# A change to a kernel

A Trainium2 kernel in Tile for eight cores. Each change is traced through the code before it is run; then its result is given, and at the end why.

## The reference

~~~python
import numpy as np
import jax
import jax.numpy as jnp
def _softmax(x, axis=-1):
    return jax.nn.softmax(x, axis=axis)
def _gelu(x):
    return jax.nn.gelu(x, approximate=True)
def _silu(x):
    return jax.nn.silu(x)
def _sigmoid(x):
    return jax.nn.sigmoid(x)
def _layernorm(x, axis=-1, eps=1e-05):
    m = jnp.mean(x, axis=axis, keepdims=True)
    v = jnp.var(x, axis=axis, keepdims=True)
    return (x - m) / jnp.sqrt(v + eps)
def _scatter_add(tgt, idx, src, axis=0):
    return tgt.at[idx].add(src)
def _segment_sum(src, seg, n):
    return jax.ops.segment_sum(src, seg, n)
kernel_name = 'mk_adaln_d1_jaxref_r8_c58ec4'
def setup_float32(seed: int=0):
    np.random.seed(seed)
    _w = jnp.asarray
    def _L0_attn_setup():
        import jax, jax.numpy as jnp
        import numpy as np
        N_HEADS = 16
        HIDDEN = 128
        HEAD_DIM = 64
        BSZ = 4
        SEQ = 128
        SCALE = HEAD_DIM ** (-0.5)
        key = jax.random.key(0)
        k_x, k_q, k_k, k_v, k_o = jax.random.split(key, 5)
        s = HIDDEN ** (-0.5)
        return {'x': jax.random.normal(k_x, (BSZ, SEQ, HIDDEN), dtype=jnp.float32), 'wq': jax.random.normal(k_q, (N_HEADS * HEAD_DIM, HIDDEN), dtype=jnp.float32) * s, 'wk': jax.random.normal(k_k, (N_HEADS * HEAD_DIM, HIDDEN), dtype=jnp.float32) * s, 'wv': jax.random.normal(k_v, (N_HEADS * HEAD_DIM, HIDDEN), dtype=jnp.float32) * s, 'wo': jax.random.normal(k_o, (HIDDEN, N_HEADS * HEAD_DIM), dtype=jnp.float32) * s}
    _L0_attn_in = _L0_attn_setup()
    def _L0_ffn_setup():
        import jax, jax.numpy as jnp
        import numpy as np
        B, T, C = (2, 128, 128)
        H = 512
        E_R, E_S, K = (8, 2, 2)
        def _rmsnorm(x, g):
            eps = jnp.finfo(x.dtype).eps
            return x * jax.lax.rsqrt(jnp.mean(x * x, axis=-1, keepdims=True) + eps) * g
        def _experts_mlp(x, g, W1, b1, W2, b2):
            xn = _rmsnorm(x, g)
            h = jnp.einsum('btc,ech->bteh', xn, W1) + b1
            h = jax.nn.gelu(h, approximate=False)
            return jnp.einsum('bteh,ehc->btec', h, W2) + b2
        key = jax.random.key(0)
        ks = jax.random.split(key, 12)
        s = 0.02
        return {'u': jax.random.normal(ks[0], (B, T, C), dtype=jnp.float32), 'g_shared': jnp.ones((C,), jnp.float32), 'W1_s': jax.random.normal(ks[1], (E_S, C, H), jnp.float32) * s, 'b1_s': jax.random.normal(ks[2], (E_S, H), jnp.float32) * s, 'W2_s': jax.random.normal(ks[3], (E_S, H, C), jnp.float32) * s, 'b2_s': jax.random.normal(ks[4], (E_S, C), jnp.float32) * s, 'g_routed': jnp.ones((C,), jnp.float32), 'W1_r': jax.random.normal(ks[5], (E_R, C, H), jnp.float32) * s, 'b1_r': jax.random.normal(ks[6], (E_R, H), jnp.float32) * s, 'W2_r': jax.random.normal(ks[7], (E_R, H, C), jnp.float32) * s, 'b2_r': jax.random.normal(ks[8], (E_R, C), jnp.float32) * s, 'centroids': jax.random.normal(ks[9], (C, E_R), jnp.float32) * s}
    _L0_ffn_in = _L0_ffn_setup()
    _L0_c = _w((lambda *s: np.random.randn(*s).astype(np.float32) * 0.05)(8, 128))
    _L0_wmod = _w((lambda *s: np.random.randn(*s).astype(np.float32) * 0.05)(128, 6 * 128) * 128 ** (-0.5))
    _d = {'L0_attn_x': _L0_attn_in['x'], 'L0_attn_wq': _L0_attn_in['wq'], 'L0_attn_wk': _L0_attn_in['wk'], 'L0_attn_wv': _L0_attn_in['wv'], 'L0_attn_wo': _L0_attn_in['wo'], 'L0_ffn_g_shared': _L0_ffn_in['g_shared'], 'L0_ffn_W1_s': _L0_ffn_in['W1_s'], 'L0_ffn_b1_s': _L0_ffn_in['b1_s'], 'L0_ffn_W2_s': _L0_ffn_in['W2_s'], 'L0_ffn_b2_s': _L0_ffn_in['b2_s'], 'L0_ffn_g_routed': _L0_ffn_in['g_routed'], 'L0_ffn_W1_r': _L0_ffn_in['W1_r'], 'L0_ffn_b1_r': _L0_ffn_in['b1_r'], 'L0_ffn_W2_r': _L0_ffn_in['W2_r'], 'L0_ffn_b2_r': _L0_ffn_in['b2_r'], 'L0_ffn_centroids': _L0_ffn_in['centroids'], 'L0_c': _L0_c, 'L0_wmod': _L0_wmod}
    _x0 = _d['L0_attn_x']
    _d['L0_attn_x'] = jax.random.normal(jax.random.fold_in(jax.random.key(0), 1), (8, 512, 128), dtype=_x0.dtype)
    del _x0
    return _d
def reference_float32(L0_attn_x, L0_attn_wq, L0_attn_wk, L0_attn_wv, L0_attn_wo, L0_ffn_g_shared, L0_ffn_W1_s, L0_ffn_b1_s, L0_ffn_W2_s, L0_ffn_b2_s, L0_ffn_g_routed, L0_ffn_W1_r, L0_ffn_b1_r, L0_ffn_W2_r, L0_ffn_b2_r, L0_ffn_centroids, L0_c, L0_wmod):
    def _L0_attn_ref(x, wq, wk, wv, wo):
        import jax, jax.numpy as jnp
        import numpy as np
        N_HEADS = 16
        HIDDEN = 128
        HEAD_DIM = 64
        BSZ = 4
        SEQ = 128
        SCALE = HEAD_DIM ** (-0.5)
        bsz, seqlen, _ = x.shape
        xq = jnp.einsum('bsh,oh->bso', x, wq)
        xk = jnp.einsum('bsh,oh->bso', x, wk)
        xv = jnp.einsum('bsh,oh->bso', x, wv)
        xq = xq.reshape(bsz, N_HEADS, seqlen, HEAD_DIM)
        xk = xk.reshape(bsz, N_HEADS, seqlen, HEAD_DIM)
        xv = xv.reshape(bsz, N_HEADS, seqlen, HEAD_DIM)
        scores = jnp.einsum('bhid,bhjd->bhij', xq, xk) * SCALE
        scores = jax.nn.softmax(scores, axis=-1)
        out = jnp.einsum('bhij,bhjd->bhid', scores, xv)
        out = out.reshape(bsz, seqlen, N_HEADS * HEAD_DIM)
        return jnp.einsum('bso,ho->bsh', out, wo)
    def _L0_ffn_ref(u, g_shared, W1_s, b1_s, W2_s, b2_s, g_routed, W1_r, b1_r, W2_r, b2_r, centroids):
        import jax, jax.numpy as jnp
        import numpy as np
        B, T, C = (2, 128, 128)
        H = 512
        E_R, E_S, K = (8, 2, 2)
        def _rmsnorm(x, g):
            eps = jnp.finfo(x.dtype).eps
            return x * jax.lax.rsqrt(jnp.mean(x * x, axis=-1, keepdims=True) + eps) * g
        def _experts_mlp(x, g, W1, b1, W2, b2):
            xn = _rmsnorm(x, g)
            h = jnp.einsum('btc,ech->bteh', xn, W1) + b1
            h = jax.nn.gelu(h, approximate=False)
            return jnp.einsum('bteh,ehc->btec', h, W2) + b2
        h_s = _experts_mlp(u, g_shared, W1_s, b1_s, W2_s, b2_s).sum(axis=-2)
        scores = jax.nn.sigmoid(u @ centroids)
        gpk, i_topk = jax.lax.top_k(scores, K)
        gk = gpk / scores.sum(axis=-1, keepdims=True)
        routed_all = _experts_mlp(u, g_routed, W1_r, b1_r, W2_r, b2_r)
        routed_topk = jnp.take_along_axis(routed_all, i_topk[..., None], axis=2)
        h_r = (gk[..., None] * routed_topk).sum(axis=-2)
        return u + h_s + h_r
    x = L0_attn_x
    mod = (_silu(L0_c) @ L0_wmod).reshape(L0_c.shape[0], 6, 1, -1)
    sa, ca, ga, sb, cb, gb = (mod[:, 0], mod[:, 1], mod[:, 2], mod[:, 3], mod[:, 4], mod[:, 5])
    ga = (2 * (ga >= 0) - 1) * jnp.maximum(jnp.abs(ga), 0.25)
    gb = (2 * (gb >= 0) - 1) * jnp.maximum(jnp.abs(gb), 0.25)
    h = _layernorm(x, axis=-1) * (1 + ca) + sa
    x = x + ga * _L0_attn_ref(h, L0_attn_wq, L0_attn_wk, L0_attn_wv, L0_attn_wo)
    h = _layernorm(x, axis=-1) * (1 + cb) + sb
    x = x + gb * _L0_ffn_ref(h, L0_ffn_g_shared, L0_ffn_W1_s, L0_ffn_b1_s, L0_ffn_W2_s, L0_ffn_b2_s, L0_ffn_g_routed, L0_ffn_W1_r, L0_ffn_b1_r, L0_ffn_W2_r, L0_ffn_b2_r, L0_ffn_centroids)
    return x
_drawn_inputs = setup_float32
def setup_float32(seed=0):
    import zlib
    import numpy as np
    out = dict(_drawn_inputs(seed))
    spreads = {'L0_ffn_g_shared': (1.0, 0.6), 'L0_ffn_g_routed': (1.0, 0.6)}
    factors = {'L0_ffn_W1_s': 2.922,
     'L0_ffn_b1_s': 8.0,
     'L0_ffn_W2_s': 2.837,
     'L0_ffn_b2_s': 8.0,
     'L0_ffn_W1_r': 8.0,
     'L0_ffn_b1_r': 8.0,
     'L0_ffn_W2_r': 8.0,
     'L0_ffn_b2_r': 44.843,
     'L0_ffn_centroids': 8.0}
    for name, (base, spread) in spreads.items():
        noise = np.random.default_rng([zlib.crc32(name.encode()), seed]).standard_normal(out[name].shape)
        drawn = base * np.exp(spread * noise) if base else spread * noise
        out[name] = jnp.asarray(drawn.astype(out[name].dtype))
    for name, factor in factors.items():
        out[name] = (out[name] * factor).astype(out[name].dtype)
    return out
def setup_inputs():
    return {k: jnp.asarray(v).astype(jnp.bfloat16) for k, v in setup_float32(0).items()}
def reference(**inputs):
    out = reference_float32(**{k: v.astype(jnp.float32) for k, v in inputs.items()})
    return jax.tree.map(lambda v: v.astype(jnp.bfloat16), out)
~~~

## The kernel

This version passes the check below. Parts that the changes do not touch are left out, as marked.

~~~python
from contextlib import ExitStack
from concourse import mybir, bass
import concourse.tile as tile
from concourse.masks import make_identity
from concourse.replica_groups import CoreAddress, get_dma_mask_from_physical, logical_to_physical_core_id
AF = mybir.ActivationFunctionType
ALU = mybir.AluOpType
BF = mybir.dt.bfloat16
F32 = mybir.dt.float32
ET = mybir.EngineType
SHIFT = -40.0
PSUM = bass.MemoryType.PSUM
def input_shard_spec():
    b = ("core_a", "core_b", "hbm")
    return {"L0_attn_x": (b, None, None), "L0_c": (b, None)}
def bc(ap, shape):
    return ap.broadcast_to(shape)
def kernel(tc, ins, outs):
    nc = tc.nc
    out = outs[0]
    V, A, G, T = nc.vector, nc.scalar, nc.gpsimd, nc.tensor
    with ExitStack() as es:
        cp = es.enter_context(tc.tile_pool(name="const", bufs=1))
        wp = es.enter_context(tc.tile_pool(name="work", bufs=2))
        es.enter_context(tc.manual_schedule(engines={ET.PE, ET.Activation, ET.DVE, ET.Pool}))
        xin = ins["L0_attn_x"]
        X0 = cp.tile([128, 128], BF, name="X0")
        X1 = cp.tile([128, 3, 128], BF, name="X1")
        col = cp.tile([128, 3], BF, name="col")
        W3 = [cp.tile([128, 8, 128], BF, name=f"W{i}") for i in range(3)]
        wmA = cp.tile([128, 256], BF, name="wmA")
        wmB = cp.tile([128, 512], BF, name="wmB")
        wo = cp.tile([128, 1024], BF, name="wo")
        b1t = cp.tile([10, 512], BF, name="b1t")
        b2 = cp.tile([10, 128], BF, name="b2")
        cen = cp.tile([128, 8], BF, name="cen")
        W1 = cp.tile([128, 10, 512], BF, name="W1")
        W2 = cp.tile([128, 10, 4, 128], BF, name="W2")
        def xg(g):
            return X0[:] if g == 0 else X1[:, g - 1, :]
        def qkv(i, k):
            return dict(out=W3[i][:], in_=ins[k].rearrange("(b p) c -> p b c" if i == 2 else "(p b) c -> p b c", b=8))
        nc.sync.dma_start(out=X0[:], in_=xin[0].rearrange("(h q p) c -> q h p c", h=2, q=4)[0])
        nc.scalar.dma_start(out=col[:, 0:1], in_=ins["L0_c"].rearrange("a c -> c a"))
        G.dma_start(out=wmA[:], in_=ins["L0_wmod"][:, 0:256])
# ... lines 46 to 48 left out
        for hf in range(2):
            nc.sync.dma_start(out=X1[64 * hf:64 * hf + 64], in_=xin[0, 256 * hf + 64:256 * hf + 256, :].rearrange("(g p) c -> p g c", p=64))
        nc.sync.dma_start(out=wmB[:], in_=ins["L0_wmod"][:, 256:768])
        nc.sync.dma_start(out=wo[:], in_=ins["L0_attn_wo"][:, :])
        nc.sync.dma_start(out=col[:, 1:2], in_=ins["L0_ffn_g_shared"][:].rearrange("(c a) -> c a", a=1))
        nc.sync.dma_start(out=col[:, 2:3], in_=ins["L0_ffn_g_routed"][:].rearrange("(c a) -> c a", a=1))
        nc.sync.dma_start(out=cen[:], in_=ins["L0_ffn_centroids"][:, :])
        nc.sync.dma_start(out=b1t[0:2, :], in_=ins["L0_ffn_b1_s"][:, :])
        nc.sync.dma_start(out=b1t[2:10, :], in_=ins["L0_ffn_b1_r"][:, :])
        nc.sync.dma_start(out=W1[:, 0:2], in_=ins["L0_ffn_W1_s"].rearrange("e c h -> c e h"))
        nc.sync.dma_start(out=W1[:, 2:10], in_=ins["L0_ffn_W1_r"].rearrange("e c h -> c e h"))
        nc.sync.dma_start(out=W2[:, 0:2], in_=ins["L0_ffn_W2_s"].rearrange("e (p k) c -> p e k c", k=4))
        nc.sync.dma_start(out=W2[:, 2:10], in_=ins["L0_ffn_W2_r"].rearrange("e (p k) c -> p e k c", k=4))
        nc.sync.dma_start(out=b2[0:8, :], in_=ins["L0_ffn_b2_r"][:, :])
        nc.sync.dma_start(out=b2[8:10, :], in_=ins["L0_ffn_b2_s"][:, :])
        b1k = cp.tile([128, 3, 128], BF, name="b1k")
        G.memset(b1k[:], 0.0)
        nc.sync.dma_start(out=b1k[0:4, 0, :], in_=ins["L0_ffn_b1_s"][0].rearrange("(p k) -> k p", k=4))
        for e in range(2):
            nc.sync.dma_start(out=b1k[0:4, e + 1, :], in_=ins["L0_ffn_b1_r"][e].rearrange("(p k) -> k p", k=4))
        A.preload_act_table_set("natural_log_exp_and_others")
        warm = cp.tile([128, 512], BF, name="warm")
        V.memset(warm[:], 0.0)
        idf = cp.tile([128, 128], F32, name="idf")
        make_identity(nc, idf[:])
        idb = cp.tile([128, 128], BF, name="idb")
        G.tensor_copy(idb[:], idf[:])
        mhalf = cp.tile([128, 3, 1], F32, name="mhalf")
        G.memset(mhalf[:], -0.5)
        ebase = cp.tile([128, 8], F32, name="ebase")
        G.memset(ebase[:], 2.718281828459045)
        hT, QT, KT, VA, OT = [], [], [], [], []
        for g in range(4):
            hT.append(cp.tile([128, 128], BF, name=f"hT{g}"))
            QT.append(cp.tile([128, 2, 16, 32], BF, name=f"QT{g}"))
            KT.append(cp.tile([128, 2, 16, 32], BF, name=f"KT{g}"))
            VA.append(cp.tile([128, 2, 2, 4, 65], BF, name=f"VA{g}"))
            OT.append(cp.tile([128, 8, 128], BF, name=f"OT{g}"))
            G.memset(VA[g][:, :, :, :, 64:65], 1.0)
        WT = [cp.tile([128, 1024], BF, name=f"WT{i}") for i in range(3)]
        WoT = cp.tile([128, 8, 128], BF, name="WoT")
        mrow = cp.tile([128, 4, 128], F32, name="mrow")
        gbb = cp.tile([128, 128], BF, name="gbb")
        saca = cp.tile([128, 2], F32, name="saca")
        b1T = cp.tile([128, 4, 10], F32, name="b1T")
        cenf = cp.tile([128, 8], F32, name="cenf")
        Rall = cp.tile([128, 8, 2, 4, 1], F32, name="Rall")
        xT = cp.tile([128, 512], BF, name="xT")
        lg = cp.tile([128, 4, 8], F32, name="lg")
        pw = cp.tile([128, 4, 8], F32, name="pw")
        nl = cp.tile([128, 4, 8], F32, name="nl")
        bounce = nc.dram_tensor("bounce", [512, 128], F32)
        base4 = cp.tile([128, 4, 128], F32, name="base4")
        bs4 = cp.tile([128, 4, 128], F32, name="bs4")
        psI = tc.tile_pool(name="psI", bufs=1, space=PSUM)
        pi_ = psI.__enter__()
        bk = [pi_.tile([128, 512], F32, name=f"bk{i}") for i in range(8)]
        def mt(shape, dt, name):
            return pm_.tile(shape, dt, tag="m", name=name)
        def small(name, n=1):
            return wp.tile([128, n], F32, tag=name, name=name)
        def rstd_pool(var, eps, tag):
            e, r = small(tag + "e"), small(tag + "r")
            G.tensor_scalar(e[:], var, eps, None, op0=ALU.add)
            G.tensor_tensor(r[:], e[:], mhalf[:, 0], op=ALU.pow)
            return r
        def rstd_act(var, eps, tag):
            e, r = small(tag + "e"), small(tag + "r")
            A.activation(e[:], var, AF.Ln, bias=eps)
            A.activation(r[:], e[:], AF.Exp, scale=-0.5)
            return r
        def stats(x, mv):
            st = small("bs6", 6)
            V.bn_stats(st[:], x)
            V.bn_aggr(mv, st[:])
        def ln1_t(g, xn):
            pt = mt([128, 128], BF, "pt")
            T.transpose(pt[:], xn[:], idb[:])
            return pt
        def ln1_b(g, pt):
            V.tensor_scalar(hT[g][:], pt[:], saca[:, 1:2], saca[:, 0:1], op0=ALU.mult, op1=ALU.add)
        def wtr(i, pa, pb):
            for b in range(8):
                T.transpose((pa if b < 5 else pb)[:, 128 * (b % 5):128 * (b % 5) + 128], W3[i][:, b, :], idb[:])
        def wev(i, pa, pb):
            for cp_, p, lo, n in ((V.tensor_copy, pa, 0, 5), (A.copy, pb, 5, 3)):
                cp_(WT[i][:].rearrange("h (c b q) -> h b c q", b=8, c=16)[:, lo:lo + n], p[:, 0:128 * n].rearrange("h (b c q) -> h b c q", b=n, c=16))
        def qkm(g, i, half, pq):
            for c in range(8):
                pos = 4 * (c % 2) + c // 2
                for hf in range(2):
                    T.matmul(pq[64 * hf:64 * hf + 64, 64 * pos:64 * pos + 64], lhsT=WT[i][:, 64 * (8 * half + c):64 * (8 * half + c) + 64],
                             rhs=hT[g][:, 64 * hf:64 * hf + 64], start=True, stop=True)
        def qkc(g, i, half, pq, copy, pp=slice(0, 2), lo=0, hi=8):
            copy((QT, KT)[i][g][:, pp, 8 * half + lo:8 * half + hi, :], pq[:].rearrange("p (c q t) -> p q c t", c=8, q=2)[:, pp, lo:hi, :])
        def qk(g, i, half, copy):
            pq = mt([128, 512], F32, "pq")
            qkm(g, i, half, pq)
            qkc(g, i, half, pq, copy)
        def vproj(g, hf, copy):
            wv = WT[2][:].rearrange("p (i j r) -> p i j r", i=2, j=4)
            pv = mt([128, 512], F32, "pv")
            for pp in range(2):
                for j in range(4):
                    T.matmul(pv[32 * j:32 * j + 32, 256 * pp:256 * pp + 256], lhsT=hT[g][:, 64 * hf + 32 * pp:64 * hf + 32 * pp + 32],
                             rhs=wv[:, :, j, :], start=True, stop=True, tile_position=(0, 32 * j))
            copy(VA[g][:, hf, :, :, 0:64], pv[:].rearrange("p (a b d) -> p a b d", a=2, b=4))
        VS = {}
        def vfull(g, hf, copy):
            if hf == 0:
                VS[g] = wp.tile([128, 16, 65], BF, tag="VS", name="VS")
# ... lines 160 to 164 left out
            if hf == 2:
                vb = nc.dram_tensor(f"vb{g}", [128, 1040], BF)
# ... lines 167 to 171 left out
        def S_(n):
            q, jb = n // 4, n % 4
            g, pp = q // 2, q % 2
            S = St[n] = ps_.tile([128, 2, 512], F32, tag="s", name="S")
            for hd in range(2):
                T.matmul(S[:, hd, :], lhsT=KT[g][64 * hd:64 * hd + 64, pp, 4 * jb:4 * jb + 4, :],
                         rhs=QT[g][64 * hd:64 * hd + 64, pp, :, :], start=True, stop=True)
        def E_(n):
            P = Pt[n] = wp.tile([128, 2, 512], BF, tag="P", name="P", bufs=6)
            A.activation(P[:], St.pop(n)[:], AF.Exp, scale=0.125, bias=SHIFT)
        def AV_(n):
            q, jb = n // 4, n % 4
            g, pp = q // 2, q % 2
            if jb == 0:
                Ot[q] = po_.tile([128, 2, 512], F32, tag="o", name="O")
            P = Pt.pop(n)
            O = Ot[q][:, :, 0:260].rearrange("p h (b d) -> p h b d", b=4)
            if n > 26 and jb < 3:
                T.matmul(Ot[q][:, 0, 260:512], lhsT=idb[:], rhs=warm[:, 0:252], start=(jb == 0), stop=False, skip_group_check=True)
            for hd in range(2):
                for ib in range(4):
                    T.matmul(O[:, hd, ib, :], lhsT=P[:, hd, 128 * ib:128 * ib + 128], rhs=VA[g][:, hd, pp, jb, :],
                             start=(jb == 0 and ib == 0 and not (n > 26 and hd == 0)), stop=(jb == 3 and ib == 3), skip_group_check=True)
            if jb == 3:
                norm(q)
        Ons = {}
        def norm(q):
            O = Ot.pop(q)[:, :, 0:260].rearrange("p h (b d) -> p h b d", b=4)
            V.reciprocal(Rall[:, q], O[:, :, :, 64:65])
            On = Ons[q] = wp.tile([128, 2, 4, 64], BF, tag="On", name="On", bufs=4)
            V.tensor_mul(On[:], O[:, :, :, 0:64], bc(Rall[:, q], [128, 2, 4, 64]))
        def otr(q):
            g, pp = q // 2, q % 2
            pT = mt([128, 2, 2, 128], BF, "pT")
            for hd in range(2):
                for i2 in range(2):
                    T.transpose(pT[:, hd, i2, :], Ons[q][:, hd, 2 * i2:2 * i2 + 2, :], idb[:])
            dst = OT[g][:].rearrange("p k (h q t) -> p h k q t", h=2, q=2)[:, :, :, pp, :]
            V.tensor_copy(dst, pT[:].rearrange("p h i (c t) -> p h (i c) t", c=4))
        st = [dict() for _ in range(4)]
        def post1(g):
            py = st[g]["py"] = mt([128, 128], F32, "py")
            T.matmul(py[:], lhsT=idb[:], rhs=xg(g), start=True, stop=False)
            for k in range(8):
                T.matmul(py[:], lhsT=OT[g][:, k, :], rhs=WoT[:, k, :], start=False, stop=(k == 7))
        def post2(g):
            py = st[g]["py"]
            mv = small("mv", 2)
            stats(py[:], mv[:])
            x1 = st[g]["x1"] = wp.tile([128, 128], F32, tag="x1", name="x1")
            V.tensor_copy(x1[:], py[:])
            r = rstd_pool(mv[:, 1:2], 1e-5, "b")
            u = st[g]["u"] = wp.tile([128, 128], F32, tag="u", name="u")
            G.tensor_scalar(u[:], x1[:], mv[:, 0:1], r[:], op0=ALU.subtract, op1=ALU.mult)
            G.tensor_mul(u[:], u[:], mrow[:, 2, :])
            G.tensor_add(u[:], u[:], mrow[:, 1, :])
        def msq(u, eps=0.0):
            junk = wp.tile([128, 128], F32, tag="junk", name="junk")
            ms = small("ms")
            V.tensor_tensor_reduce(junk[:], u[:], u[:], 1.0 / 128, eps, op0=ALU.mult, op1=ALU.add, accum_out=ms[:])
            return ms
        def post3(g):
            u = st[g]["u"]
            r2 = rstd_pool(msq(u)[:], 1.1920929e-07, "c")
            ur = st[g]["ur"] = wp.tile([128, 128], BF, tag="ur", name="ur")
            G.tensor_scalar(ur[:], u[:], r2[:], None, op0=ALU.mult)
        def post4(g, copy=V.tensor_copy):
            pt = mt([128, 128], BF, "ptu")
            T.transpose(pt[:], st[g]["ur"][:], idb[:])
            copy(xT[:].rearrange("c (h q t) -> c h q t", h=2, q=4)[:, :, g, :], pt[:].rearrange("c (h t) -> c h t", h=2))
        def post5(g):
            u, x1 = st[g]["u"], st[g]["x1"]
            pu = mt([128, 128], F32, "pu")
            T.transpose(pu[:], u[:], idf[:])
            uT = st[g]["uT"] = wp.tile([128, 128], F32, tag="uT", name="uT")
            V.tensor_copy(uT[:], pu[:])
            if g < 3:
                base(g)
        def post45(g):
            p = mt([128, 256], F32, "p45")
            pt, pu = p[:, 0:64].bitcast(BF), p[:, 128:256]
            T.transpose(pt, st[g]["ur"][:], idb[:])
            T.transpose(pu, st[g]["u"][:], idf[:])
            uT = st[g]["uT"] = wp.tile([128, 128], F32, tag="uT", name="uT")
            V.tensor_copy(xT[:].rearrange("c (h q t) -> c h q t", h=2, q=4)[:, :, g, :], pt.rearrange("c (h t) -> c h t", h=2))
            V.tensor_copy(uT[:], pu)
            base(g)
        def base(g):
            u, x1 = st[g]["u"], st[g]["x1"]
            G.tensor_mul(bs4[:, g], u[:], mrow[:, 3, :])
            G.tensor_add(bs4[:, g], bs4[:, g], x1[:])
        def rebase():
            for hf in range(2):
                nc.sync.dma_start(out=bounce[256 * hf:256 * hf + 256, :].rearrange("(q t) c -> t q c", q=4), in_=bs4[64 * hf:64 * hf + 64])
            nc.sync.dma_start(out=base4[:], in_=bounce[:, :].rearrange("(p t) c -> p t c", t=4))
        def post6(g):
            pl = mt([128, 8], F32, "pl")
            T.matmul(pl[:], lhsT=st[g]["uT"][:], rhs=cenf[:], start=True, stop=True)
            V.tensor_copy(lg[:, g, :], pl[:])
            V.tensor_scalar(nl[:, g, :], lg[:, g, :], -1.0, 87.0, op0=ALU.mult, op1=ALU.min)
            if g == 0:
                later.append(lambda: A.activation(pw[:, 0, :], nl[:, 0, :], AF.Exp))
        def pwr(g):
            G.tensor_tensor(pw[:, g, :], ebase[:], nl[:, g, :], op=ALU.pow)
        def chain1(g):
            py = st[g]["py"]
            mv = small("mv", 2)
            stats(py[:], mv[:])
            r = rstd_pool(mv[:, 1:2], 1e-5, "b")
            tt = wp.tile([128, 128], F32, tag="tt", name="tt")
            V.scalar_tensor_tensor(tt[:], in0=py[:], scalar=mv[:, 0:1], in1=mrow[:, 2, :], op0=ALU.subtract, op1=ALU.mult)
            x1 = st[g]["x1"] = wp.tile([128, 128], F32, tag="x1", name="x1")
            V.tensor_copy(x1[:], py[:])
            st[g]["tt"], st[g]["r"] = tt, r
        def chain2(g):
            u = st[g]["u"] = wp.tile([128, 128], F32, tag="u", name="u")
            V.scalar_tensor_tensor(u[:], in0=st[g]["tt"][:], scalar=st[g]["r"][:], in1=mrow[:, 1, :], op0=ALU.mult, op1=ALU.add)
            r2 = st[g]["r2"] = small("cr")
            G.tensor_tensor(r2[:], msq(u, 1.1920929e-07)[:], mhalf[:, 0], op=ALU.pow)
        def chain3(g):
            ur = st[g]["ur"] = wp.tile([128, 128], BF, tag="ur", name="ur")
            V.tensor_scalar(ur[:], st[g]["u"][:], st[g]["r2"][:], None, op0=ALU.mult)
        def warmup(k, n=512):
            for _ in range(k):
                T.matmul(bk[7][:, 0:n], lhsT=warm[:, 0:128], rhs=warm[:, 0:n], start=True, stop=True)
        warmup(7)
        mv0 = cp.tile([128, 2], F32, name="mv0")
# ... lines 299 to 302 left out
        shl = cp.tile([128, 2], BF, name="shl")
        V.tensor_scalar(cf[:], col[:, 0:1], -87.0, None, op0=ALU.max)
        A.activation(sl[:], cf[:], AF.Exp, scale=-1.0)
        xn0 = wp.tile([128, 128], BF, tag="xn0", name="xn0")
# ... lines 307 to 340 left out
        pm_ = es.enter_context(tc.tile_pool(name="psM", bufs=2, space=PSUM, reuse_waits="tile"))
        psO = tc.tile_pool(name="psO", bufs=1, space=PSUM, reuse_waits="tile", side="right")
        po_ = psO.__enter__()
        psS = tc.tile_pool(name="psS", bufs=2, space=PSUM, reuse_waits="tile")
        ps_ = psS.__enter__()
        def wvt():
            p2 = mt([128, 1024], BF, "pw2")
            for b in range(8):
                T.transpose(p2[:, 128 * b:128 * b + 128], W3[2][:, b, :], idb[:])
            V.tensor_copy(WT[2][:], p2[:])
# ... lines 351 to 353 left out
        bg = {n: [] for n in range(33)}
        mvs = cp.tile([128, 3, 2], F32, name="mvs")
        r13 = cp.tile([128, 3, 1], F32, name="r13")
        xns = [cp.tile([128, 128], BF, name=f"xn{g}") for g in range(1, 4)]
        def ln1_next(gs, E):
            for g in gs:
                stats(X1[:, g, :], mvs[:, g, :])
            r = r13[:, gs[0]:gs[-1] + 1]
            G.tensor_scalar(r, mvs[:, gs[0]:gs[-1] + 1, 1:2], 1e-5, None, op0=ALU.add)
            G.tensor_tensor(r, r, mhalf[:, 0:len(gs)], op=ALU.pow)
            return lambda: [E.tensor_scalar(xns[g][:], X1[:, g, :], mvs[:, g, 0:1], r13[:, g], op0=ALU.subtract, op1=ALU.mult) for g in gs]
        def late_const():
            prow = mt([128, 512], F32, "prow")
            for q in range(2):
                T.matmul(prow[:], lhsT=bc(shl[:, q:q + 1], [128, 128]), rhs=wmB[:], start=(q == 0), stop=(q == 1))
            return prow
        def late_sign():
            for k in (0, 3):
                m = mrow[:, k, :]
                ge = wp.tile([128, 128], F32, tag="ge", name="ge")
                lt = wp.tile([128, 128], F32, tag="lt", name="lt")
                hi = wp.tile([128, 128], F32, tag="hi", name="hi")
                lo = wp.tile([128, 128], F32, tag="lo", name="lo")
# ... lines 377 to 385 left out
        def late_b1():
            p = mt([128, 4, 10], BF, "pb1")
            for k in range(4):
                T.transpose(p[:, k, :], b1t[:].rearrange("e (p k) -> e k p", k=4)[:, k, :], idb[0:10, 0:10])
            V.tensor_copy(b1T[:], p[:])
            G.tensor_copy(cenf[:], cen[:])
        def w1s(e0, e1):
            V.tensor_scalar(W1[:, e0:e1], W1[:, e0:e1], col[:, 1 + (e0 >= 2):2 + (e0 >= 2)], None, op0=ALU.mult)
        def w2s(e):
            V.tensor_mul(W2[:, e], W2[:, e], bc(gbb[:].rearrange("p (a c) -> p a c", a=1), [128, 4, 128]))
        def w2p(e):
            G.tensor_mul(W2[:, e], W2[:, e], bc(gbb[:].rearrange("p (a c) -> p a c", a=1), [128, 4, 128]))
        def b2s():
            G.tensor_mul(b2[:], b2[:], gbb[0:10, :])
        def add(n, f, *a):
            bg[n].append(lambda: f(*a))
        def hTn(g):
            ln1_b(g, ln1_t(g, xns[g - 1]))
        def ga_wo(h):
            p = mt([128, 512], BF, "pwo")
            for k in range(4):
                T.transpose(p[:, 128 * k:128 * k + 128], wo[:, 512 * h + 128 * k:512 * h + 128 * k + 128], idb[:])
            V.tensor_mul(WoT[:, 4 * h:4 * h + 4], p[:].rearrange("p (k c) -> p k c", k=4), bc(mrow[:, 0:1, :], [128, 4, 128]))
        C = V.tensor_copy
        later = []
        def D(dst, src):
            later.append(lambda: A.copy(dst, src))
        ctx = {}
# ... lines 414 to 442 left out
        add(18, vfull, 3, 2, None)
        add(18, w1s, 0, 1)
        add(19, qk, 3, 0, 0, C)
        add(19, w1s, 2, 3)
        add(20, qk, 3, 0, 1, D)
        add(21, qk, 3, 1, 0, C)
        add(22, w1s, 3, 4)
        add(23, qk, 3, 1, 1, C)
        for q in range(7):
            bg[4 * q + 6 - (q == 5) + (q == 6) + (q == 0)].insert(0, lambda q=q: otr(q))
        for g, t in enumerate(((17, 18, 20, 21, 23, 27), (24, 25, 26, 27, 28, None), (26, 27, 28, 29, None, None))):
            add(t[0], post1, g)
            bg[t[1]].insert(0, lambda g=g: chain1(g))
            add(t[2], chain2, g)
            add(t[3], chain3, g)
            if t[4]:
                bg[t[4]].insert(len(bg[t[4]]) * (g == 0), lambda g=g: post45(g))
            if t[5]:
                add(t[5], post6, g)
# ... lines 462 to 474 left out
        for n in range(32):
# ... lines 476 to 484 left out
            for k in avs.get(n, []):
                AV_(k)
            for f in bg[n]:
                f()
        psS.__exit__(None, None, None)
        psH = es.enter_context(tc.tile_pool(name="psH", bufs=3, space=PSUM, reuse_waits="tile"))
        psX = es.enter_context(tc.tile_pool(name="psX", bufs=1, space=PSUM, reuse_waits="tile"))
        acc = cp.tile([128, 4, 128], F32, name="acc")
        G4 = cp.tile([128, 4, 10], F32, name="G4")
        gT = cp.tile([10, 512], F32, name="gT")
        gTb = cp.tile([10, 512], BF, name="gTb")
        GTs, Ys = {}, {}
        ORD = [0, 2, 3, 4, 5, 6, 7, 8, 9, 1]
        def up(i, lo=0, hi=256, rep=1):
            e, hb = ORD[i // 4], i % 4
            if i not in GTs:
                GTs[i] = wp.tile([128, 512], BF, tag="gl", name="gl", bufs=8)[:]
            n = hi - lo
            H = psH.tile([128, 2, n], F32, tag="h", name="H")
            for _ in range(rep):
                T.matmul(H[:], lhsT=W1[:, e, :].rearrange("c (p k) -> c k p", k=4)[:, hb, :],
                         rhs=xT[:].rearrange("c (h t) -> c h t", h=2)[:, :, lo:hi], start=True, stop=True)
            if n == 192:
                A.activation(GTs[i][:, 0:384].rearrange("p (q h t) -> p h q t", q=3, h=2), H[:].rearrange("p h (q t) -> p h q t", q=3), AF.Gelu, bias=b1T[:, hb, e:e + 1])
            else:
                A.activation(GTs[i].rearrange("p (h t) -> p h t", h=2)[:, :, lo:hi], H[:], AF.Gelu, bias=b1T[:, hb, e:e + 1])
        Ht, Yh = {}, {}
        def last_bias(k):
            H = Ht[k] = psH.tile([128, 4, 2, 64], F32, tag="h", name="H")
            T.matmul(H[:].rearrange("c k h t -> c k (h t)"), lhsT=b1k[:, k, :], rhs=bc(idb[:, 0:4].rearrange("p (k a) -> p k a", a=1), [128, 4, 128]),
                     start=True, stop=False, skip_group_check=True)
        def last_up(k):
            H = Ht[k]
            for hb in range(4):
                T.matmul(H[:, hb], lhsT=W1[:, ORD[k], :].rearrange("c (p k) -> c k p", k=4)[:, hb, :],
                         rhs=xT[:].rearrange("c (h t) -> c h t", h=2)[:, :, 192:256], start=False, stop=(hb == 3), skip_group_check=True)
            A.activation(G0[k][:, :, 384:512].rearrange("p k (h t) -> p k h t", h=2), H[:], AF.Gelu)
        def down_g(i, gs):
            k, hb = i // 4, i % 4
            if k not in Yh:
                Yh[k] = psX.tile([128, 4, 128], F32, name="Yx") if k == 2 else psY.tile([128, 4, 128], F32, tag="y", name="Y")
            for g in gs:
                T.matmul(Yh[k][:, g, :], lhsT=G0[k][:, hb, 128 * g:128 * g + 128], rhs=W2[:, ORD[k], hb, :],
                         start=(hb == 0 and g == 0), stop=(hb == 3 and g == 3), skip_group_check=True)
        def combine_g(k, gt):
            if k == 0:
                V.tensor_add(bs4[:], bs4[:], Yh[0][:])
                return
            for g in range(4):
                V.scalar_tensor_tensor(bs4[:, g], in0=Yh[k][:, g, :], scalar=gt[:, g, ORD[k] - 2:ORD[k] - 1], in1=bs4[:, g], op0=ALU.mult, op1=ALU.add)
        def down(i):
            k, hb = i // 4, i % 4
            e = ORD[k]
            if hb == 0:
                Ys[k] = mt([128, 4, 128], F32, "Ym") if k == 3 else psY.tile([128, 4, 128], F32, tag="y", name="Y")
            for t in range(4):
                T.matmul(Ys[k][:, t, :], lhsT=GTs[i].rearrange("h (p t) -> h t p", t=4)[:, t, :], rhs=W2[:, e, hb, :],
                         start=(hb == 0 and t == 0), stop=(hb == 3 and t == 3), skip_group_check=True)
        def router():
            sc = wp.tile([128, 4, 8], F32, tag="sc", name="sc")
            m8 = wp.tile([128, 4, 8], F32, tag="m8", name="m8")
            mk = wp.tile([128, 4, 8], F32, tag="mk", name="mk")
            sm = wp.tile([128, 4, 1], F32, tag="sm", name="sm")
            gt = wp.tile([128, 4, 10], F32, tag="gt", name="gt")
            V.memset(gt[:, :, 8:10], 1.0)
            for g in range(4):
                V.max(m8[:, g, :], lg[:, g, :])
            V.tensor_tensor(mk[:], lg[:], bc(m8[:, :, 1:2], [128, 4, 8]), op=ALU.is_ge)
            V.tensor_scalar(sc[:], pw[:], 1.0, None, op0=ALU.add)
            V.reciprocal(sc[:], sc[:])
            V.reduce_sum(sm[:], sc[:], axis=mybir.AxisListType.X)
            V.tensor_mul(mk[:], mk[:], sc[:])
            V.reciprocal(sm[:], sm[:])
            V.tensor_mul(gt[:, :, 0:8], mk[:], bc(sm[:], [128, 4, 8]))
            return gt
        def router1(gt):
            pg = mt([10, 4, 128], F32, "pg")
            for g in range(4):
                T.transpose(pg[:, g, :], gt[:, g, :], idf[:])
            V.tensor_copy(gT[:].rearrange("e (h q t) -> e q h t", h=2, q=4), pg[:].rearrange("e q (h t) -> e q h t", h=2))
            G.tensor_copy(gTb[:], gT[:])
        def router2():
            p4 = mt([128, 4, 10], F32, "p4")
            for t in range(4):
                T.transpose(p4[:, t, :], gT[:].rearrange("e (p t) -> e t p", t=4)[:, t, :], idf[0:10, 0:10])
            V.tensor_copy(G4[:], p4[:])
        def bias2():
            pb = mt([128, 4, 128], F32, "pb")
            for t in range(4):
                T.matmul(pb[:, t, :], lhsT=gTb[:].rearrange("e (p t) -> e t p", t=4)[:, t, :], rhs=b2[:], start=True, stop=True)
            V.tensor_add(acc[:], acc[:], pb[:])
        def combine(k, first=True):
            e = ORD[k]
            if first and k == 3:
                V.tensor_mul(acc[:], Ys[k][:], bc(G4[:, :, e - 2:e - 1], [128, 4, 128]))
                return
            for t in range(4):
                V.scalar_tensor_tensor(acc[:, t, :], in0=Ys[k][:, t, :], scalar=G4[:, t, e - 2:e - 1], in1=acc[:, t, :], op0=ALU.mult, op1=ALU.add)
        ones = cp.tile([128, 1], BF, name="ones")
        G.memset(ones[:], 1.0)
        okh = cp.tile([128, 64], BF, name="okh")
        okl = cp.tile([128, 64], BF, name="okl")
        cnt = cp.tile([1, 1], F32, name="cnt")
        flag = cp.tile([1, 1], mybir.dt.int32, name="flag")
        def guard0():
            R = Rall[:].rearrange("p q h b a -> p (q h b a)")
            G.tensor_scalar(okh[:], R, 1e25, None, op0=ALU.is_le)
            G.tensor_scalar(okl[:], R, 1e-30, None, op0=ALU.is_ge)
            G.tensor_mul(okh[:], okh[:], okl[:])
        def guard1():
            pk = guard["pk"] = mt([1, 64], F32, "pk")
            T.matmul(pk[:], lhsT=ones[:], rhs=okh[:], start=True, stop=True)
        def guard2():
            V.reduce_sum(cnt[:], guard["pk"][:], axis=mybir.AxisListType.X)
            V.tensor_scalar(flag[:], cnt[:], 8191.5, None, op0=ALU.is_lt)
        guard = {}
        NE = 12
        G0 = [cp.tile([128, 4, 512], BF, name=f"G0_{k}") for k in range(3)]
        for i in range(NE):
            GTs[i] = G0[i // 4][:, i % 4, :]
        AV_(31)
        A.preload_act_table_set("gelu_and_others")
        post4(2, A.copy)
        for i in range(3):
            up(i, 0, 192)
        otr(7)
        up(3, 0, 192)
        post5(2)
        pwr(1)
        up(4, 0, 192)
        post1(3)
        chain1(3)
        w1s(5, 6)
        psO.__exit__(None, None, None)
        psY = es.enter_context(tc.tile_pool(name="psY", bufs=2, space=PSUM, side="right", reuse_waits="tile"))
        for i in range(5, NE):
            up(i, 0, 192)
            if i == 5:
                chain2(3)
                post6(2)
            if i == 8:
                w1s(6, 7)
            down_g(i - 5, range(3))
        chain3(3)
        last_bias(0)
        down_g(NE - 5, range(3))
        post4(3)
        post5(3)
        pwr(2)
        last_bias(1)
        last_up(0)
        post6(3)
        pwr(3)
        base(3)
        last_bias(2)
        last_up(1)
        down_g(NE - 4, range(3))
        last_up(2)
        L = 3
        gt = router()
        guard0()
        for i in range(NE, 40 + L):
            if i < 40:
                up(i)
            if i == NE:
                for j in range(NE - 3, NE):
                    down_g(j, range(3))
            if i < NE + 3:
                for hb in range(4):
                    down_g(4 * (i - NE) + hb, (3,))
            else:
                down(i - L)
            k = (i - L) // 4
            if (i - L) % 4 == 1:
                if k + 2 < 10:
                    w2s(ORD[k + 2])
                if k + 4 < 10:
                    w1s(ORD[k + 4], ORD[k + 4] + 1)
            if i == NE + 4:
                router1(gt)
                combine_g(0, gt)
            if i == NE + 6:
                router2()
                combine_g(1, gt)
                combine(3)
            if i == NE + 7:
                combine_g(2, gt)
                rebase()
            if i == 33:
                guard1()
            if i == 36:
                guard2()
            if i == 30:
                bias2()
            if (i - L) % 4 == 3:
                if 3 < k < 9:
                    combine(k)
                if k == 6:
                    V.tensor_add(acc[:], acc[:], base4[:])
        OBf = cp.tile([128, 4, 128], BF, name="OBf")
        def final():
            V.tensor_add(OBf[:], Ys[9][:], acc[:])
        final()
        def exact_pair(q):
            g, pp = q // 2, q % 2
            On = Ons[q] = wp.tile([128, 2, 4, 64], BF, tag="On", name="On", bufs=4)
            mx, ls = small("mx", 8), small("ls", 8)
            def score(k):
                hs = slice(64 * (k // 4), 64 * (k // 4) + 64)
                S = psH.tile([128, 512], F32, tag="h", name="Sx")
                T.matmul(S[:], lhsT=QT[g][hs, pp, 4 * (k % 4):4 * (k % 4) + 4, :], rhs=KT[g][hs, pp, :, :], start=True, stop=True)
                return S
# ... lines 697 to 699 left out
            O = mt([128, 8, 64], F32, "Ox")
            for k in range(8):
                P = wp.tile([128, 512], BF, tag="Px", name="Px")
# ... lines 703 to 706 left out
                PT = wp.tile([128, 4, 128], BF, tag="PTx", name="PTx")
# ... lines 708 to 714 left out
        def exact():
            for g in range(4):
# ... lines 717 to 721 left out
                chain3(g)
                post4(g)
                post5(g)
                post6(g)
                if g > 0:
                    pwr(g)
                if g == 3:
                    base(g)
            for f in later:
                f()
            later.clear()
            rebase()
            gt = router()
            router1(gt)
            router2()
            GTs.clear()
            for k in range(10):
                for hb in range(4):
                    up(4 * k + hb)
                for hb in range(4):
                    down(4 * k + hb)
                if k == 0:
                    V.tensor_add(acc[:], Ys[0][:], base4[:])
                    bias2()
                elif k < 9:
# ... lines 747 to 751 left out
        NC = 4
        every = [cp.tile([128, 8, 512], BF, name=f"every{h}") for h in range(NC)]
# ... lines 754 to 772 left out
~~~

## The check

Each version is built for the chip and then run in the instruction-level simulator with its race detector on. The run must end, and the outputs must be finite and agree with the reference within bounds. A version can fail by a data race, a semaphore race, a deadlock, NaN or inf, wrong values, a read of memory that it has not written, or a refusal by the build. The simulator fills memory that was never written with NaN and refuses most reads of bytes that still belong to an earlier tile. Tile gives a tile its slot at its first write; tiles of one tag take their slots in the order in which the code first writes them, while other ready work may be reordered; a deadlock over slots is found when the kernel is built.

## Change 1, to the kernel above

~~~diff
--- before.py
+++ after.py
@@ -61,10 +61,10 @@
         nc.sync.dma_start(out=W2[:, 2:10], in_=ins["L0_ffn_W2_r"].rearrange("e (p k) c -> p e k c", k=4))
         nc.sync.dma_start(out=b2[0:8, :], in_=ins["L0_ffn_b2_r"][:, :])
         nc.sync.dma_start(out=b2[8:10, :], in_=ins["L0_ffn_b2_s"][:, :])
-        b1k = cp.tile([128, 3, 128], BF, name="b1k")
+        b1k = cp.tile([128, 4, 128], BF, name="b1k")
         G.memset(b1k[:], 0.0)
         nc.sync.dma_start(out=b1k[0:4, 0, :], in_=ins["L0_ffn_b1_s"][0].rearrange("(p k) -> k p", k=4))
-        for e in range(2):
+        for e in range(3):
             nc.sync.dma_start(out=b1k[0:4, e + 1, :], in_=ins["L0_ffn_b1_r"][e].rearrange("(p k) -> k p", k=4))
         A.preload_act_table_set("natural_log_exp_and_others")
         warm = cp.tile([128, 512], BF, name="warm")
@@ -97,8 +97,10 @@
         lg = cp.tile([128, 4, 8], F32, name="lg")
         pw = cp.tile([128, 4, 8], F32, name="pw")
         nl = cp.tile([128, 4, 8], F32, name="nl")
+        gbounce = nc.dram_tensor("gbounce", [512, 10], F32)
         bounce = nc.dram_tensor("bounce", [512, 128], F32)
         base4 = cp.tile([128, 4, 128], F32, name="base4")
+        hs4 = cp.tile([128, 4, 128], F32, name="hs4")
         bs4 = cp.tile([128, 4, 128], F32, name="bs4")
         psI = tc.tile_pool(name="psI", bufs=1, space=PSUM)
         pi_ = psI.__enter__()
@@ -200,12 +202,18 @@
             V.reciprocal(Rall[:, q], O[:, :, :, 64:65])
             On = Ons[q] = wp.tile([128, 2, 4, 64], BF, tag="On", name="On", bufs=4)
             V.tensor_mul(On[:], O[:, :, :, 0:64], bc(Rall[:, q], [128, 2, 4, 64]))
+        st7 = {}
         def otr(q):
-            g, pp = q // 2, q % 2
-            pT = mt([128, 2, 2, 128], BF, "pT")
+            otr_t(q)
+            otr_c(q)
+        def otr_t(q):
+            pT = st7["pT"] = mt([128, 2, 2, 128], BF, "pT")
             for hd in range(2):
                 for i2 in range(2):
                     T.transpose(pT[:, hd, i2, :], Ons[q][:, hd, 2 * i2:2 * i2 + 2, :], idb[:])
+        def otr_c(q):
+            g, pp = q // 2, q % 2
+            pT = st7["pT"]
             dst = OT[g][:].rearrange("p k (h q t) -> p h k q t", h=2, q=2)[:, :, :, pp, :]
             V.tensor_copy(dst, pT[:].rearrange("p h i (c t) -> p h (i c) t", c=4))
         st = [dict() for _ in range(4)]
@@ -247,7 +255,7 @@
             V.tensor_copy(uT[:], pu[:])
             if g < 3:
                 base(g)
-        def post45(g):
+        def post45(g, b=True):
             p = mt([128, 256], F32, "p45")
             pt, pu = p[:, 0:64].bitcast(BF), p[:, 128:256]
             T.transpose(pt, st[g]["ur"][:], idb[:])
@@ -255,14 +263,15 @@
             uT = st[g]["uT"] = wp.tile([128, 128], F32, tag="uT", name="uT")
             V.tensor_copy(xT[:].rearrange("c (h q t) -> c h q t", h=2, q=4)[:, :, g, :], pt.rearrange("c (h t) -> c h t", h=2))
             V.tensor_copy(uT[:], pu)
-            base(g)
+            if b:
+                base(g)
         def base(g):
             u, x1 = st[g]["u"], st[g]["x1"]
             G.tensor_mul(bs4[:, g], u[:], mrow[:, 3, :])
             G.tensor_add(bs4[:, g], bs4[:, g], x1[:])
-        def rebase():
+        def rebase(b):
             for hf in range(2):
-                nc.sync.dma_start(out=bounce[256 * hf:256 * hf + 256, :].rearrange("(q t) c -> t q c", q=4), in_=bs4[64 * hf:64 * hf + 64])
+                nc.sync.dma_start(out=bounce[256 * hf:256 * hf + 256, :].rearrange("(q t) c -> t q c", q=4), in_=b[64 * hf:64 * hf + 64])
             nc.sync.dma_start(out=base4[:], in_=bounce[:, :].rearrange("(p t) c -> p t c", t=4))
         def post6(g):
             pl = mt([128, 8], F32, "pl")
@@ -448,8 +457,8 @@
         add(21, qk, 3, 1, 0, C)
         add(22, w1s, 3, 4)
         add(23, qk, 3, 1, 1, C)
-        for q in range(7):
-            bg[4 * q + 6 - (q == 5) + (q == 6) + (q == 0)].insert(0, lambda q=q: otr(q))
+        for q in range(6):
+            bg[4 * q + 6 - (q == 5) + (q == 0)].insert(0, lambda q=q: otr(q))
         for g, t in enumerate(((17, 18, 20, 21, 23, 27), (24, 25, 26, 27, 28, None), (26, 27, 28, 29, None, None))):
             add(t[0], post1, g)
             bg[t[1]].insert(0, lambda g=g: chain1(g))
@@ -491,7 +500,6 @@
         psX = es.enter_context(tc.tile_pool(name="psX", bufs=1, space=PSUM, reuse_waits="tile"))
         acc = cp.tile([128, 4, 128], F32, name="acc")
         G4 = cp.tile([128, 4, 10], F32, name="G4")
-        gT = cp.tile([10, 512], F32, name="gT")
         gTb = cp.tile([10, 512], BF, name="gTb")
         GTs, Ys = {}, {}
         ORD = [0, 2, 3, 4, 5, 6, 7, 8, 9, 1]
@@ -522,21 +530,21 @@
         def down_g(i, gs):
             k, hb = i // 4, i % 4
             if k not in Yh:
-                Yh[k] = psX.tile([128, 4, 128], F32, name="Yx") if k == 2 else psY.tile([128, 4, 128], F32, tag="y", name="Y")
+                Yh[k] = mt([128, 4, 128], F32, "Ym") if k == 3 else psX.tile([128, 4, 128], F32, name="Yx") if k == 2 else psY.tile([128, 4, 128], F32, tag="y", name="Y")
             for g in gs:
                 T.matmul(Yh[k][:, g, :], lhsT=G0[k][:, hb, 128 * g:128 * g + 128], rhs=W2[:, ORD[k], hb, :],
                          start=(hb == 0 and g == 0), stop=(hb == 3 and g == 3), skip_group_check=True)
         def combine_g(k, gt):
             if k == 0:
-                V.tensor_add(bs4[:], bs4[:], Yh[0][:])
+                V.tensor_copy(hs4[:], Yh[0][:])
                 return
             for g in range(4):
-                V.scalar_tensor_tensor(bs4[:, g], in0=Yh[k][:, g, :], scalar=gt[:, g, ORD[k] - 2:ORD[k] - 1], in1=bs4[:, g], op0=ALU.mult, op1=ALU.add)
+                V.scalar_tensor_tensor(hs4[:, g], in0=Yh[k][:, g, :], scalar=gt[:, g, ORD[k] - 2:ORD[k] - 1], in1=hs4[:, g], op0=ALU.mult, op1=ALU.add)
         def down(i):
             k, hb = i // 4, i % 4
             e = ORD[k]
             if hb == 0:
-                Ys[k] = mt([128, 4, 128], F32, "Ym") if k == 3 else psY.tile([128, 4, 128], F32, tag="y", name="Y")
+                Ys[k] = psY.tile([128, 4, 128], F32, tag="y", name="Y")
             for t in range(4):
                 T.matmul(Ys[k][:, t, :], lhsT=GTs[i].rearrange("h (p t) -> h t p", t=4)[:, t, :], rhs=W2[:, e, hb, :],
                          start=(hb == 0 and t == 0), stop=(hb == 3 and t == 3), skip_group_check=True)
@@ -558,16 +566,16 @@
             V.tensor_mul(gt[:, :, 0:8], mk[:], bc(sm[:], [128, 4, 8]))
             return gt
         def router1(gt):
-            pg = mt([10, 4, 128], F32, "pg")
+            for hf in range(2):
+                nc.sync.dma_start(out=gbounce[256 * hf:256 * hf + 256, :].rearrange("(q t) e -> t q e", q=4), in_=gt[64 * hf:64 * hf + 64])
+            nc.sync.dma_start(out=G4[:], in_=gbounce[:, :].rearrange("(p t) e -> p t e", t=4))
+            gtb = ctx["gtb"] = wp.tile([128, 4, 10], BF, tag="gtb", name="gtb")
+            G.tensor_copy(gtb[:], gt[:])
+        def router2():
+            pg = mt([10, 4, 128], BF, "pg")
             for g in range(4):
-                T.transpose(pg[:, g, :], gt[:, g, :], idf[:])
-            V.tensor_copy(gT[:].rearrange("e (h q t) -> e q h t", h=2, q=4), pg[:].rearrange("e q (h t) -> e q h t", h=2))
-            G.tensor_copy(gTb[:], gT[:])
-        def router2():
-            p4 = mt([128, 4, 10], F32, "p4")
-            for t in range(4):
-                T.transpose(p4[:, t, :], gT[:].rearrange("e (p t) -> e t p", t=4)[:, t, :], idf[0:10, 0:10])
-            V.tensor_copy(G4[:], p4[:])
+                T.transpose(pg[:, g, :], ctx["gtb"][:, g, :], idb[:])
+            V.tensor_copy(gTb[:].rearrange("e (h q t) -> e q h t", h=2, q=4), pg[:].rearrange("e q (h t) -> e q h t", h=2))
         def bias2():
             pb = mt([128, 4, 128], F32, "pb")
             for t in range(4):
@@ -575,7 +583,7 @@
             V.tensor_add(acc[:], acc[:], pb[:])
         def combine(k, first=True):
             e = ORD[k]
-            if first and k == 3:
+            if first and k == 4:
                 V.tensor_mul(acc[:], Ys[k][:], bc(G4[:, :, e - 2:e - 1], [128, 4, 128]))
                 return
             for t in range(4):
@@ -598,15 +606,18 @@
             V.reduce_sum(cnt[:], guard["pk"][:], axis=mybir.AxisListType.X)
             V.tensor_scalar(flag[:], cnt[:], 8191.5, None, op0=ALU.is_lt)
         guard = {}
-        NE = 12
-        G0 = [cp.tile([128, 4, 512], BF, name=f"G0_{k}") for k in range(3)]
+        NE = 16
+        G0 = [cp.tile([128, 4, 512], BF, name=f"G0_{k}") for k in range(4)]
         for i in range(NE):
             GTs[i] = G0[i // 4][:, i % 4, :]
+        post4(2)
         AV_(31)
         A.preload_act_table_set("gelu_and_others")
-        post4(2, A.copy)
-        for i in range(3):
-            up(i, 0, 192)
+        up(0, 0, 192)
+        otr_t(6)
+        up(1, 0, 192)
+        otr_c(6)
+        up(2, 0, 192)
         otr(7)
         up(3, 0, 192)
         post5(2)
@@ -617,41 +628,50 @@
         w1s(5, 6)
         psO.__exit__(None, None, None)
         psY = es.enter_context(tc.tile_pool(name="psY", bufs=2, space=PSUM, side="right", reuse_waits="tile"))
-        for i in range(5, NE):
+        D = 5
+        for i in range(5, 12):
             up(i, 0, 192)
             if i == 5:
                 chain2(3)
                 post6(2)
             if i == 8:
                 w1s(6, 7)
-            down_g(i - 5, range(3))
+            down_g(i - D, range(3))
         chain3(3)
-        last_bias(0)
-        down_g(NE - 5, range(3))
-        post4(3)
-        post5(3)
+        up(12, 0, 192)
+        down_g(12 - D, range(3))
+        post45(3, False)
         pwr(2)
-        last_bias(1)
-        last_up(0)
+        up(13, 0, 192)
+        down_g(13 - D, range(3))
         post6(3)
         pwr(3)
         base(3)
+        up(14, 0, 192)
+        last_bias(0)
+        up(15, 0, 192)
+        down_g(14 - D, range(3))
+        last_up(0)
+        last_bias(1)
+        last_up(1)
+        down_g(15 - D, range(3))
         last_bias(2)
-        last_up(1)
-        down_g(NE - 4, range(3))
         last_up(2)
-        L = 3
+        down_g(16 - D, range(3))
+        last_bias(3)
+        last_up(3)
+        L = 4
         gt = router()
         guard0()
         for i in range(NE, 40 + L):
             if i < 40:
                 up(i)
-            if i == NE:
-                for j in range(NE - 3, NE):
-                    down_g(j, range(3))
-            if i < NE + 3:
+            if i < NE + 4:
+                down_g(i - NE + 12, range(3))
                 for hb in range(4):
                     down_g(4 * (i - NE) + hb, (3,))
+                if i == NE:
+                    combine_g(0, gt)
             else:
                 down(i - L)
             k = (i - L) // 4
@@ -660,21 +680,22 @@
                     w2s(ORD[k + 2])
                 if k + 4 < 10:
                     w1s(ORD[k + 4], ORD[k + 4] + 1)
+            if i == NE + 2:
+                router1(gt)
+                combine_g(1, gt)
+            if i == NE + 3:
+                combine_g(2, gt)
             if i == NE + 4:
-                router1(gt)
-                combine_g(0, gt)
-            if i == NE + 6:
+                combine_g(3, gt)
+                G.tensor_add(hs4[:], hs4[:], bs4[:])
+                rebase(hs4)
+            if i == 29:
                 router2()
-                combine_g(1, gt)
-                combine(3)
-            if i == NE + 7:
-                combine_g(2, gt)
-                rebase()
             if i == 33:
                 guard1()
             if i == 36:
                 guard2()
-            if i == 30:
+            if i == 32:
                 bias2()
             if (i - L) % 4 == 3:
                 if 3 < k < 9:
@@ -730,7 +751,7 @@
             for f in later:
                 f()
             later.clear()
-            rebase()
+            rebase(bs4)
             gt = router()
             router1(gt)
             router2()
~~~

### Trace

1. The hunks in order.
   - `b1k` grows to 4 rows of 128, and its DMA loop to `range(3)`.
   - New DRAM `gbounce` [512,10] F32 and new SBUF `hs4` [128,4,128] F32.
   - `otr` splits into `otr_t` and `otr_c`, handing `pT` (tag "m") over through `st7`.
   - `post45` gains flag `b`; `rebase` takes its source tile.
   - The early `otr` loop becomes `range(6)`; `gT` goes.
   - `down_g` puts k == 3 in tag "m"; `combine_g` targets `hs4`; `down` uses `psY` only.
   - `router1` becomes DMAs through `gbounce` plus a BF copy `gtb`; `router2` does BF transposes into `gTb`.
   - `combine` starts `acc` at k == 4.
   - `NE` goes 12 to 16, `G0` to 4 tiles; `post4(2)` moves before `AV_(31)`, `otr(6)` after `up(0)`.
   - `D = 5`; the tail is re-ordered; `L` goes 3 to 4; the main loop's branches get new trip numbers.
   - `exact` calls `rebase(bs4)`.

2. `b1k`: does row 3 hold the right bias? `last_bias(3)` serves ORD[3] = 4, routed index 2. The loop at e = 2 writes `b1k[0:4, 3, :]` from `L0_ffn_b1_r[2]`. The other partitions come from `G.memset(b1k[:], 0.0)`. The row is right.

3. `otr` split: can `pT` be replaced between its halves? Written order is `otr_t(6)`, `up(1)`, `otr_c(6)`. `up` takes from `psH`, not tag "m", and does not write `st7`. `otr(7)` follows, and `post1(3)`, which reads `OT[3]`, comes after both. `Ons[6]` comes from `norm(6)` in `AV_(27)`; tag "On" has 4 buffers, so `norm(7)` takes the slot of `Ons[3]`, whose transposes were issued long before. This closes.

4. `post4(2)` before `AV_(31)`: is `st[2]["ur"]` written? `chain3(2)` is queued at trip 29 of the loop. Yes. The copy is now on VectorE, which may read PSUM.

5. `D = 5` rebinds `def D(dst, src)`. Is the function still needed? `add(20, qk, 3, 0, 1, D)` bound the function object earlier, and the `bg` loop ran before the rebinding. Lines of `exact` are left out; the printed ones do not use `D`.

6. Matmul indices in the tail, with range(3). The loop i = 5..11 gives `down_g` 0..6; then `12 - D` to `16 - D` give 7, 8, 9, 10, 11. Main trips 16..19 give 12..15 through `i - NE + 12`. Column group 3 is `4 * (i - NE) + hb`: 0..15. Every (i, g) pair occurs once. Within each bank the first matmul is hb 0, g 0 with `start`, the last is hb 3, g 3 with `stop`. By the Trainium skill's PSUM page, one `first_mm` clears the whole bank's bits over the quadrants, so g 1 to 3 overwrite first and then add.

7. Slots. Is any PSUM tag short?
   - `psH`, 3 buffers: up(14), last_bias(0), up(15), then last_bias(1) reuses up(14)'s slot after its Gelu. At last_bias(2) the slot of bias 0 was read in `last_up(0)`. No cycle.
   - Tag "m", 2 buffers: `Yh[3]` is held from trip 16 to `combine_g(3)` at trip 20. No printed "m" tile is taken between; `router2` at 29, `bias2` at 32 and `guard1` at 33 follow.
   - `psY`: `Ys[4]` at trip 20 needs `Yh[0]` read (trip 16); `Ys[5]` at trip 24 needs `Yh[1]` read (trip 18).
   - "gl", 8 buffers: with L = 4 at most five are live.

8. Gates. Is `G4` written before `combine(4)`? The gather into `G4` is at trip 18; `combine(4)` is at i - L = 19, trip 23. The `gbounce` layout with `(q t)` out and `(p t)` in matches `bounce`. `gtb` is written by GpSimd SBUF to SBUF; the transposes use BF input, `idb` and BF output. `acc` starts at k == 4, `base4` is added at k == 6 (trip 31), `bias2` at 32. Nothing is lost here. `hs4` starts with a copy of `Yh[0]`, adds k = 1, 2, 3, then `bs4`, which includes `base(3)`.

9. Moved start and lag against the weight scaling. The unchanged lines are `if (i - L) % 4 == 1:` with `w2s(ORD[k + 2])` and `w1s(ORD[k + 4], ORD[k + 4] + 1)`. Do the same trips still occur?
   - Before: `range(12, 43)`, L = 3. Trip 12 has i - L = 9, 9 % 4 = 1, k = 2: `w2s(ORD[4])` = expert 5 and `w1s(ORD[6])` = expert 7. Trip 16 has 13, k = 3: `w2s(6)`, `w1s(8)`.
   - After: `range(16, 44)`, L = 4. Trip 16 has 12, 12 % 4 = 0. Trip 17 has 13, k = 3: `w2s(6)`, `w1s(8)`. The value 9 would need i = 13, outside the range.
   So the k = 2 firing is gone.

10. Does the diff put it elsewhere? The tail holds `w1s(5, 6)` and `w1s(6, 7)`, both present before; no added line calls `w2s` or `w1s`. Could the left-out lines 462 to 474 already scale expert 5's W2? They are the same in both versions, and both functions scale in place, so a call there would have scaled twice in the passing kernel. After the change W2[5] has one factor fewer of `gbb`, and W1[7] one fewer of `g_routed`.

11. Who reads these? `down(16..19)` uses `W2[:, 5]`, and `combine(4)` adds routed expert index 3. `up(24..27)` uses `W1[:, 7]` for routed index 5. The reference multiplies by `gb`, floored at 0.25 in magnitude. `c` and `wmod` are small, so most gates are near 0.25, positive or negative: the contribution is about four times too large and often of the wrong sign. `g_routed` is exp(0.6 noise), far from 1. W1_r and W2_r are scaled by 8, so routed outputs are of order one. Top-2 of 8 sends roughly a quarter of the tokens to each expert. The error is far above bf16 rounding; both weights were DMA-loaded, so values stay finite.

12. Remaining places. SBUF growth is 4 KiB for `G0`, 2 KiB for `hs4`, a little for `b1k` and `gtb`, less 2 KiB for `gT`; the total cannot be formed. `uT` of group 3 is written by `post45(3, False)` before `post6(3)`, and `base(3)` follows separately. `rebase(hs4)` is issued after the GpSimd add, a dependency on the tile.

13. Forecast: the build and run should end with ordered, written, finite data. The certain fault, on every schedule, is the missing k = 2 scaling of W2[5] and W1[7], which shows up as finite wrong outputs.

Verdict before the run: it gives wrong values (chance of passing: 4 in 100).

### Result

The version gave wrong values.

~~~text
AssertionError: relative error 5.996250e-01 > 2e-2
assert 0.599625032227806 < 0.02
~~~

## Trying a fix

Steps 9 to 11 found this fault: relative error 5.996250e-01 against 2e-2 is the finite error they forecast. `NE = 16` with `L = 4` skips i - L = 9, so the k = 2 calls for `ORD[4]` and `ORD[6]` must be issued explicitly.

~~~diff
--- before.py
+++ after.py
@@ -672,4 +672,6 @@
                     down_g(4 * (i - NE) + hb, (3,))
                 if i == NE:
+                    w2s(ORD[4])
+                    w1s(ORD[6], ORD[6] + 1)
                     combine_g(0, gt)
             else:
~~~

At trip 16 VectorE scales W2[5] and W1[7] once each, before `down(16)` at trip 20 and `up(24)` at trip 24 read them. The periodic branch resumes at trip 17 with experts 6 and 8, so nothing is scaled twice. No space or slot is added. The remaining risk is a second value fault or race hidden by the large error, for instance in the left-out lines; the printed layouts and gates agree. Chance of passing: 90 in 100.

The patched version passed the check.

The patched version passed, which confirms that the two missing scalings were the whole fault the check could see; the patched version was not run on a chip. The patch cures the fault. It adds two VectorE operations at i = 16, ahead of `combine_g(0, gt)`, and takes back no part of the change. The same calls could also stand before the loop; no run tested either call alone.

## Why change 1 failed

The rule that decides the case is the code's loop arithmetic, not a chip rule: a condition on `i - L` fires on trips fixed by the start and the lag together. Before the change, `range(12, 43)` with `L = 3` began on a firing trip, and that alone gave W2[5] its factor of `gbb` and W1[7] its factor of `g_routed`. A chip would compute the same wrong result (not run).

The trace in hindsight. The forecast was right. Step 9 decided it by recounting the first trips under the old and new `NE` and `L`; steps 10 and 11 followed the two weights to their readers. Step 10 reasoned about left-out lines 462 to 474 from double scaling in the earlier kernel; the pass with the two calls added settles that doubt. Step 11's size of the error, "about four times too large", is an estimate that the message does not test. The pass of the patched version, which differs from the failing one in these two calls, also supports the closures on slots, gates and matmul order in steps 6 to 8 in the simulator.

To carry over. When a change shifts a loop's start or its lag, recount which trips each unchanged modulo condition still fires on, and check that every in-place scaling lost at the first trips is issued elsewhere before its reader.
